# A change to a kernel

A Trainium2 kernel in raw Bass. Each change is traced through the code before it is run; then its result is given, and at the end why.

## The inputs

From the reference program:

~~~python
kernel_name = 'mk_macaron_d2_jaxref_r4_281ae0'
~~~

The reference program's inputs, by name, type and shape:

~~~text
L0_attn_x: float32 [16, 512, 256]
L0_attn_Wqkv: float32 [3, 768, 256]
L0_attn_bqkv: float32 [3, 768]
L0_attn_Wout: float32 [3, 256, 256]
L0_attn_bout: float32 [3, 256]
L0_ffn_W_up: float32 [1024, 256]
L0_ffn_W_down: float32 [256, 1024]
L0_ffn_W_q: float32 [512, 256]
L0_ffn_keys: float32 [4, 64, 2, 64]
L0_ffn_down_embed: float32 [1024, 256]
L0_ffn_up_embed: float32 [1024, 256]
L1_attn_Wq: float32 [256, 256]
L1_attn_Wk: float32 [256, 256]
L1_attn_Wv: float32 [256, 256]
L1_ffn_W_r: float32 [256, 256]
L1_ffn_W_k: float32 [256, 256]
L1_ffn_W_v: float32 [256, 256]
L1_ffn_mu_r: float32 [256]
L1_ffn_mu_k: float32 [256]
~~~

## The kernel

This version passes the check below. Parts that the changes do not touch are left out, as marked.

~~~python
import itertools
from contextlib import ExitStack
import numpy as np
import concourse.bass as bass
from concourse import mybir
from concourse.alu_op_type import AluOpType as ALU
ACT = mybir.ActivationFunctionType
AX = mybir.AxisListType
F32 = mybir.dt.float32
F32R = mybir.dt.float32r
P = 128
B, S, D = 16, 512, 256
N = B * S
DC = D // P
EPS = 1e-5
class Turn:
    def __init__(self, group, step, unroll):
        self.group, self.step, self.unroll = group + step // unroll if step // unroll else group, step % unroll, unroll
# ... lines 19 to 22 left out
    def exists(self, first=0, last=None):
        if not isinstance(self.group, int):
            return True
        n = self.group * self.unroll + self.step
        return n >= first and (last is None or n < last)
    def times(self, per, plus):
        return self.group * (self.unroll * per) + (self.step * per + plus)
    def rows(self, size, offset=0, count=None):
        return bass.ds(self.times(size, offset), size if count is None else count)
class Track:
    def __init__(self, sem, *marks, inc=1):
        self.sem, self.marks, self.inc = sem, marks, inc
    def mark(self, instruction, name=None):
        assert name is None or name in self.marks
        instruction.then_inc(self.sem, self.inc)
    def wait(self, engine, turn, name=None, alone=False):
        at = self.marks.index(name) + 1 if name else len(self.marks)
        n = len(self.marks) * self.inc
        engine.wait_ge(self.sem, turn.times(n, at * self.inc))
        if alone:
            engine.nop(nofuse=True)
# ... lines 44 to 106 left out
class Norm:
    def __init__(self, m, tiles, x_of, half):
        self.tiles, self.x_of, self.half = tiles, x_of, half
        self.bs, self.mv = m.sbuf("bs", 2, tiles, 6), m.sbuf("mv", 2, tiles, 2)
        self.ve, self.rstd = m.sbuf("ve", 2, tiles), m.sbuf("rstd", 2, tiles)
        self.d_ln = m.track("d_ln", "bn", "mv")
        self.g_ln = m.track("g_ln", "ve", "rstd")
        self.d_h = m.track("d_h")
    def statistics(self, dve, t):
        k, x = t.step % 2, self.x_of(t)
        for v in range(self.tiles):
            last = dve.bn_stats(self.bs[:, k, v, :], x[:, v, :])
        self.d_ln.mark(last, "bn")
        self.d_ln.wait(dve, t, "bn", alone=True)
        for v in range(self.tiles):
            last = dve.bn_aggr(self.mv[:, k, v, :], self.bs[:, k, v, :])
        self.d_ln.mark(last, "mv")
    def root(self, pool, t):
        k = t.step % 2
        self.d_ln.wait(pool, t, "mv", alone=True)
        self.g_ln.mark(pool.tensor_scalar(self.ve[:, k, :], self.mv[:, k, :, 1], EPS, None, ALU.add), "ve")
# ... lines 128 to 130 left out
    def scale(self, dve, t, h):
        k, x = t.step % 2, self.x_of(t)
        self.g_ln.wait(dve, t, "rstd")
        for v in range(self.tiles):
            last = dve.tensor_scalar(h[:, v, :], x[:, v, :], self.mv[:, k, v, 0:1],
# ... lines 136 to 140 left out
def row_tiles(a, t):
    return a[t.rows(S), :].rearrange("(v p) d -> p v d", p=P)
# ... lines 143 to 146 left out
V = 2
EC = EXPERTS // P
HALF = EC // 2
def expert_ffn(nc, name, src, dst, w):
    with ExitStack() as ctx:
# ... lines 152 to 222 left out
        norm = Norm(m, V, lambda t: xt[t.step % 4], half)
        shift, a_h = m.sbuf("shift", 2, 2, V), m.track("a_h")
        g_shift = m.track("g_shift", "product", "shift")
        t_hT, a_hT, d_hT = m.track("t_hT"), m.track("a_hT"), m.track("d_hT")
# ... lines 227 to 247 left out
        rows = lambda a, t: a[t.rows(V * P), :].rearrange("(v p) d -> p v d", p=P)
        first, end = Turn(0, 0, unroll), Turn(count // unroll - 1, unroll - 1, unroll)
        with nc.Block() as block:
            @block.sync
            def _(sp):
                def load(t):
                    k = t.step % 4
                    sp.dma_start(xt[k][:], rows(src, t)).then_inc(s_ld[k].sem, 16)
                def store(t):
                    k = t.step % 2
                    d_out.wait(sp, t, "1")
                    sp.dma_start(rows(dst, t), yt[k][:]).then_inc(s_st[k].sem, 16)
# ... lines 260 to 271 left out
            def _(pool):
# ... lines 273 to 301 left out
                def root(t):
                    k = t.step % 2
                    norm.root(pool, t)
                    norm.g_ln.wait(pool, t, "rstd")
                    g_shift.mark(pool.tensor_tensor(shift[:, k, 0, :], norm.mv[:, k, :, 0], norm.rstd[:, k, :], ALU.mult), "product")
                    g_shift.wait(pool, t, "product", alone=True)
# ... lines 308 to 340 left out
            def _(pe):
# ... lines 342 to 350 left out
                def similar(t, v):
                    if v == 0:
                        a_hT.wait(pe, t)
                        d_hT.wait(pe, t)
# ... lines 355 to 452 left out
            def _(act):
                def normed(t):
# ... lines 455 to 459 left out
                    for v in range(V):
                        last = act.activation(h[:, v, :], xt[t.step % 4][:, v, :], ACT.Identity,
                                              bias=shift[:, k, 1, v:v + 1], scale=norm.rstd[:, k, v:v + 1])
# ... lines 463 to 550 left out
            def _(dve):
                def front(t):
                    slot_wait(dve, s_ld, t)
                    norm.statistics(dve, t)
                def turned(t):
                    a_hT.wait(dve, t)
                    x = hT[t.step % 4]
                    d_hT.mark(dve.tensor_tensor(x[1][:].rearrange("p c n -> p (c n)"), p_sim[:],
                                                x[0][:].rearrange("p c n -> p (c n)").bitcast(F32),
                                                ALU.subtract))
                def maxes(t, v, picks):
                    if picks[0] == 0:
                        a_sim.wait(dve, t, str(v), alone=True)
# ... lines 564 to 573 left out
                def best(t, v):
                    g_cand.wait(dve, t, str(v), alone=True)
                    if (t - 1).exists():
                        a_te.wait(dve, t - 1, str(v), alone=True)
# ... lines 578 to 670 left out
def channel_mix(nc, name, src, dst, w):
    with ExitStack() as ctx:
        m = Memory(nc, ctx, name)
        T = S // P
# ... lines 675 to 689 left out
        norm = Norm(m, T, lambda t: xt[t.step % 4], half)
# ... lines 691 to 697 left out
        with nc.Block() as block:
# ... lines 699 to 724 left out
            def _(pool):
                pool.wait_ge(s_z, 2)
                norm.root(pool, Turn(0, 0, unroll))
                norm.root(pool, Turn(0, 1, unroll))
                def step(t):
                    if (t + 2).exists(last=count):
                        norm.root(pool, t + 2)
                turns(pool, count, unroll, step)
            @block.tensor
            def _(pe):
                pe.wait_ge(s_id, 16)
                def turn_h(t):
                    norm.d_h.wait(pe, t)
# ... lines 738 to 774 left out
                        turn_h(t + 1)
                    keys(t)
                    receptance(t)
                    values(t)
                turns(pe, count, unroll, step)
            @block.scalar
            def _(act):
                act.wait_ge(s_z, 1)
                def turned(t):
                    t_hT.wait(act, t)
                    if (t - 1).exists():
                        d_mix.wait(act, t - 1, "xr")
                    a_hT.mark(act.copy(hT[:, :, 1:], p_tr[:]))
                turned(Turn(0, 0, unroll))
                def step(t):
                    if (t + 1).exists(last=count):
                        turned(t + 1)
                    t_k.wait(act, t)
                    if (t - 1).exists():
                        t_v.wait(act, t - 1)
                    a_k.mark(act.activation(ks[:], p_k[:], ACT.Relu), "relu")
                    a_k.wait(act, t, "relu")
                    a_k.mark(act.activation(ks[:], ks[:], ACT.Square), "square")
                    t_r.wait(act, t)
                    if (t - 1).exists():
                        d_out.wait(act, t - 1, "rk")
                    a_r.mark(act.activation(rs[:], p_r[:], ACT.Sigmoid))
                turns(act, count, unroll, step)
            @block.vector
            def _(dve):
                dve.memset(hT[:, :, 0:1], 0.0).then_inc(s_z, 1)
                dve.memset(half[:], -0.5).then_inc(s_z, 1)
                def mix(t):
                    a_hT.wait(dve, t)
                    d_mix.mark(dve.tensor_tensor(diff[:], hT[:, :, 1:], hT[:, :, 0:S], ALU.subtract), "diff")
                    d_mix.wait(dve, t, "diff")
                    for n, out, free, mark in ((1, xk, t_k, "xk"), (0, xr, t_r, "xr")):
                        if (t - 2).exists():
                            free.wait(dve, t - 2)
                        for c in range(DC):
                            last = dve.scalar_tensor_tensor(out=out[t.step % 2][:, c, :], in0=diff[:, c, :], scalar=mu[:, n, c:c + 1],
                                                            in1=hT[:, c, 0:S], op0=ALU.mult, op1=ALU.add)
                        d_mix.mark(last, mark)
                def output(t):
                    t_v.wait(dve, t)
                    a_r.wait(dve, t)
                    if (t - 1).exists():
                        d_out.wait(dve, t - 1, "y")
                    d_out.mark(dve.tensor_tensor(rk[:], p_v[:], rs[:], ALU.mult), "rk")
                    d_out.wait(dve, t, "rk")
                    if (t - 2).exists():
                        slot_wait(dve, s_st, t - 2)
                    d_out.mark(dve.scalar_tensor_tensor(
                        out=yt[t.step % 2][:], in0=rk[:], scalar=0.5, in1=xt[t.step % 4][:],
                        op0=ALU.mult, op1=ALU.add), "y")
                def front(t):
                    slot_wait(dve, s_ld, t)
                    norm.statistics(dve, t)
                    if (t - 1).exists():
                        t_hT.wait(dve, t - 1)
                    norm.scale(dve, t, h)
                front(Turn(0, 0, unroll))
                dve.wait_ge(s_w, 16 * 5)
                mix(Turn(0, 0, unroll))
                front(Turn(0, 1, unroll))
                def step(t):
                    if (t + 1).exists(last=count):
                        mix(t + 1)
                    if (t + 2).exists(last=count):
                        front(t + 2)
                    output(t)
                turns(dve, count, unroll, step)
MH, HD = 16, D // 16
SLOT = 32
BR = 2
SEGS = S // P
BRANCH_WEIGHT = float(np.float32(1) / np.float32(3))
def dilated_attention(nc, name, src, dst, w):
    with ExitStack() as ctx:
        m = Memory(nc, ctx, name)
# ... lines 855 to 860 stand in the diff
        par, qs = m.sbuf("par", 2), m.sbuf("qs", 2)
        bqs = m.sbuf("bqs", 2, BR, DC)
        spread = m.sbuf("spread", DC, P)
        bvr = m.sbuf("bvr", BR, DC, P)
        bo, bos = m.sbuf("bo", BR, D), m.sbuf("bos", 3, D)
        ident, half = m.sbuf("ident", P), m.sbuf("half", 1)
        with ExitStack() as sub:
            load_split(nc, Memory(nc, sub, name + "w"),
                       [(w[n][br, c * P:(c + 1) * P, :], t[br][0][:, c, :], t[br][1][:, c, :], None)
                        for n, t in (("aq", wq), ("ak", wk), ("av", wv))
                        for br in range(BR) for c in range(DC)])
        xt = [m.sbuf(f"xt{k}", SEGS, D) for k in range(2)]
        xb = [m.sbuf(f"xb{k}", SEGS, D) for k in range(2)]
        yt = [m.sbuf(f"yt{k}", SEGS, D) for k in range(2)]
        h = m.sbuf("h", SEGS, D)
        hT = [[m.sbuf(f"hT{r}{k}", DC, S, dt=F32R) for k in "hl"] for r in range(2)]
        qz = [m.sbuf(f"qz{br}", DC, 2, S) for br in range(BR)]
        kT = [m.sbuf(f"kT{br}", DC, S) for br in range(BR)]
        va = [m.sbuf(f"va{br}", SEGS, MH // 2, 4, HD) for br in range(BR)]
        mneg = m.sbuf("mneg", QUAD, QUAD)
        z = [m.sbuf(f"z{k}", QUAD, QUAD) for k in range(2)]
        rz = m.sbuf("rz", SLOT)
        rzT = m.sbuf("rzT", P)
        ex = [m.sbuf(f"ex{k}", QUAD, QUAD, P) for k in range(2)]
        exT = [m.sbuf(f"exT{k}", QUAD, QUAD, P) for k in range(2)]
        rep = m.sbuf("rep", DC, P)
        oT = [[m.sbuf(f"oT{r}{br}", DC, S) for br in range(BR)] for r in range(2)]
        p_s = [m.psum(f"p_s{i}", QUAD, P) for i in range(QUAD)]
        p_t, p_pr = m.psum("p_t", QUAD, P), m.psum("p_pr", 512)
        p_e = [*p_s[0:QUAD - 1], p_t]
        p_vr, p_ox = m.psum("p_vr", 2, D), m.psum("p_ox", 2, D)
        p_v, p_rep = p_vr[:, 0, :], p_vr[:, 1, :].rearrange("p (c n) -> p c n", c=DC)
        p_o = p_ox[:, 0, :].rearrange("p (c n) -> p c n", c=DC)
        p_y, p_h = p_ox[:, 1, 0:P], p_ox[:, 1, P:2 * P]
        s_w, s_id, s_c, s_b = m.sem("s_w"), m.sem("s_id"), m.sem("s_c"), m.sem("s_b")
        rows, units = B, B * UR
        WEIGHT_DMAS = 7
        SETUP = 4
        quads = [str(b) for b in range(QUAD)]
        s_ld = [m.track(f"s_ld{k}", inc=16) for k in range(2)]
        s_st = [m.track(f"s_st{k}", inc=16) for k in range(2)]
        norm = Norm(m, SEGS, lambda r: xt[r.step % 2], half)
        g_xb = m.track("g_xb")
        parts = [str(b) for b in range(UR)]
        t_hT, d_hi, d_hT = (m.track(k, *parts) for k in ("t_hT", "d_hi", "d_hT"))
        t_qk, a_qk, t_v, a_v = (m.track(k) for k in ("t_qk", "a_qk", "t_v", "a_v"))
        t_s, d_max, a_ex, t_ex, d_ex = (m.track(k, *quads) for k in ("t_s", "d_max", "a_ex", "t_ex", "d_ex"))
        d_rz, t_rz, d_rzT = m.track("d_rz"), m.track("t_rz"), m.track("d_rzT")
        t_av, t_rep, a_rep, d_o = (m.track(k) for k in ("t_av", "t_rep", "a_rep", "d_o"))
        t_y, d_y = m.track("t_y", *parts), m.track("d_y", *parts)
        row_of = lambda t: Turn(t.group, t.step // UR, ROWS)
        ur_of = lambda t: t.step % UR
        first_unit, first_row = Turn(0, 0, ROWS * UR), Turn(0, 0, ROWS)
        last_unit = Turn(units // (ROWS * UR) - 1, ROWS * UR - 1, ROWS * UR)
        last_row = Turn(rows // ROWS - 1, ROWS - 1, ROWS)
        def evicted(e, t):
            u, r = ur_of(t), row_of(t)
            next_row, part = part_of(t)
            if next_row.exists(last=rows):
                d_hT.wait(e, next_row, str(part))
            if (r - 1).exists():
# ... lines 922 to 928 stand in the diff
            return a if br == 0 else a.rearrange("p (two k) -> p two k", two=2)
        def segment(a, br, j):
            if br == 0:
                return a[:, j * P:(j + 1) * P]
            return a.rearrange("p (k two) -> p two k", two=2)[:, j // 2, (j % 2) * P:(j % 2 + 1) * P]
        with nc.Block() as block:
            @block.sync
            def _(sp):
                def load(r):
                    sp.dma_start(xt[r.step % 2][:], row_tiles(src, r)).then_inc(s_ld[r.step % 2].sem, 16)
                load(first_row)
                sp.dma_start(ident[:], w["ident"]).then_inc(s_id, 16)
                for t, k in ((bq, "abq"), (bk, "abk"), (bv, "abv"), (par, "parity")):
                    sp.dma_start(t[:], w[k]).then_inc(s_w, 16)
                sp.dma_start(spread[0:SLOT], w["spread"]).then_inc(s_w, 16)
                sp.dma_start(bo[:].rearrange("p r d -> p (r d)"),
                             w["abo"].rearrange("(o r) d -> o (r d)", o=1).to_broadcast([P, BR * D])).then_inc(s_w, 16)
                sp.dma_start(wo[:], w["ao"].rearrange("r (c p) d -> p r c d", p=P)).then_inc(s_w, 16)
                load(first_row + 1)
                def store(r):
                    d_y.wait(sp, r)
                    sp.dma_start(row_tiles(dst, r), yt[r.step % 2][:]).then_inc(s_st[r.step % 2].sem, 16)
                def step(r):
                    if (r + 2).exists(last=rows):
                        norm.d_h.wait(sp, r)
                        g_xb.wait(sp, r)
                        load(r + 2)
                    if (r - 1).exists():
                        store(r - 1)
                turns(sp, rows, ROWS, step)
                store(last_row)
                for k in range(2):
                    sp.wait_ge(s_st[k].sem, 16 * (rows // 2))
            @block.gpsimd
            def _(pool):
                pool.wait_ge(s_c, 1)
                def biased(r):
                    slot_wait(pool, s_ld, r)
                    if (r - 2).exists():
                        d_y.wait(pool, r - 2)
                    for v in range(SEGS):
                        last = pool.tensor_tensor(xb[r.step % 2][:, v, :], xt[r.step % 2][:, v, :], bos[:, 2, :], ALU.add)
                    g_xb.mark(last)
                def scale(r):
                    k = r.step % 2
                    norm.g_ln.wait(pool, r, "rstd", alone=True)
                    if (r - 1).exists():
                        t_hT.wait(pool, r - 1, "7", alone=True)
                    for v in range(SEGS):
                        last = pool.tensor_scalar(h[:, v, :], xt[k][:, v, :], norm.mv[:, k, v, 0:1],
                                                  norm.rstd[:, k, v:v + 1], ALU.subtract, ALU.mult)
                    norm.d_h.mark(last)
                for r in (first_row, first_row + 1):
                    norm.root(pool, r)
                    scale(r)
                pool.wait_ge(s_b, 4)
                biased(first_row)
                def step(t):
# ... lines 987 to 993 stand in the diff
                turns(pool, units, ROWS * UR, step)
            @block.tensor
            def _(pe):
                pe.wait_ge(s_id, 16)
                def turn_h(r, b):
                    norm.d_h.wait(pe, r)
                    v, c = b // DC, b % DC
                    t_hT.mark(pe.transpose(p_h, h[:, v, c * P:(c + 1) * P], ident[:]), str(b))
                def project(t, c):
                    br, j, r = ur_of(t) // SEGS, t.step % SEGS, row_of(t)
                    if c == 0:
                        if br == 0 and j == 0:
                            d_hT.wait(pe, r, "7")
                        if (t - 1).exists():
                            a_qk.wait(pe, t - 1)
                    x, wt, i = hT[r.step % 2], (wq, wk)[j // DC][br], j % DC
                    last = matmul_split(pe, p_pr[:], [a[:, c, i * P:(i + 1) * P] for a in wt],
                                        [a[:, c, :] for a in x], c == 0, c == DC - 1)
                    if c == DC - 1:
                        t_qk.mark(last)
                def value(t):
                    br, j, r = ur_of(t) // SEGS, t.step % SEGS, row_of(t)
                    x = hT[r.step % 2]
                    if (t - 1).exists():
                        a_v.wait(pe, t - 1)
                    for c in range(DC):
                        last = matmul_split(pe, p_v, [segment(a[:, c, :], br, j) for a in x],
                                            [a[:, c, :] for a in wv[br]], c == 0, c == DC - 1)
                    t_v.mark(last)
                def scores(t):
                    br, j = ur_of(t) // SEGS, t.step % SEGS
                    if j == 0:
                        a_qk.wait(pe, t + (SEGS - 1))
                    if (t - 1).exists():
                        a_ex.wait(pe, t - 1, "3")
                        d_ex.wait(pe, t - 1, "2")
                    for c in range(DC):
                        for e in range(2):
                            for i in range(QUAD):
                                lanes = slice(i * SLOT, (i + 1) * SLOT)
                                mm = pe.matmul(p_s[i][:, 2 * c + e, :], qz[br][lanes, c, e, j * P:(j + 1) * P],
                                               kT[br][lanes, c, j * P:(j + 1) * P], start=True, stop=True)
                                if (c, e) == (DC - 1, 1):
                                    t_s.mark(mm, str(i))
                def turn_ex(t, i):
                    a_ex.wait(pe, t, str(i))
                    if i == QUAD - 1 and (t - 1).exists():
                        d_rzT.wait(pe, t - 1)
                    for n in range(QUAD):
                        last = pe.transpose(p_e[i][:, n, :], ex[t.step % 2][:, i, n, :], ident[:])
                    t_ex.mark(last, str(i))
                def turn_rz(t):
                    d_rz.wait(pe, t)
                    d_ex.wait(pe, t, "3")
                    t_rz.mark(pe.transpose(p_t[0:SLOT, 0, :], rz[:], ident[:]))
                def attend(t):
                    br, j = ur_of(t) // SEGS, t.step % SEGS
                    d_ex.wait(pe, t, "3")
                    a_v.wait(pe, t)
                    if (t - 1).exists():
                        d_o.wait(pe, t - 1)
                    evicted(pe, t)
                    for c in range(DC):
                        for odd in range(2):
                            for b in range(QUAD):
                                lhs = va[br][:, j, QUAD * c + b, 2 * odd:2 * odd + 2, :].rearrange("p a d -> p (a d)")
                                last = pe.matmul(p_o[SLOT * b:SLOT * (b + 1), c, :], lhs, exT[t.step % 2][:, b, 2 * c + odd, :],
                                                 start=odd == 0, stop=odd == 1)
                    t_av.mark(last)
                def repeat(t):
                    d_rzT.wait(pe, t)
                    if (t - 1).exists():
                        a_rep.wait(pe, t - 1)
                    if (t + 1 + SEGS).exists(last=units):
                        a_v.wait(pe, t + 1 + SEGS)
                    for c in range(DC):
                        last = pe.matmul(p_rep[:, c, :], spread[0:SLOT, c, :], rzT[0:SLOT, :], start=True, stop=True)
                    t_rep.mark(last)
                def put_out(r, b):
                    v, k = b // 2, b % 2
                    for br in range(BR):
                        for c in range(DC):
                            last = pe.matmul(p_y, oT[r.step % 2][br][:, c, v * P:(v + 1) * P], wo[:, br, c, k * P:(k + 1) * P],
                                             start=br == c == 0, stop=(br, c) == (BR - 1, DC - 1))
                    t_y.mark(last, str(b))
                for b in range(UR):
                    if b:
                        d_hT.wait(pe, first_row, str(b - 1))
                    turn_h(first_row, b)
                pe.wait_ge(s_w, 16 * WEIGHT_DMAS)
                pe.wait_ge(s_c, SETUP)
                d_hT.wait(pe, first_row, "7")
                for br in range(BR):
                    for c in range(DC):
                        last = pe.matmul(p_ox[:, 1, :], bvr[:, br, c, :], wo[:, br, c, :],
                                         start=br == c == 0, stop=(br, c) == (BR - 1, DC - 1))
                last.then_inc(s_b, 1)
                for j in range(SEGS):
# ... lines 1092 to 1103 stand in the diff
                    before, ahead = (t - 1).exists(), (t + SEGS).exists(last=units)
# ... lines 1105 to 1113 stand in the diff
                    turn_ex(t, 0)
                    if before:
                        attend(t - 1)
                        repeat(t - 1)
# ... lines 1118 to 1124 stand in the diff
                        put_out(r - 1, u)
                turns(pe, units, ROWS * UR, step)
                turn_ex(last_unit, 3)
                turn_rz(last_unit)
                attend(last_unit)
                repeat(last_unit)
                d_o.wait(pe, last_unit)
                for b in range(UR):
                    if b:
                        d_y.wait(pe, last_row, str(b - 1))
                    put_out(last_row, b)
            @block.scalar
            def _(act):
                def project(t):
                    br, j = ur_of(t) // SEGS, t.step % SEGS
                    t_qk.wait(act, t)
                    c = j % DC
                    if j < DC:
                        for e in range(2):
                            last = act.activation(placed(qz[br][:, c, e, :], br), natural(p_pr[:], br), ACT.Identity,
                                                  bias=bqs[:, e, br, c:c + 1], scale=qs[:, e:e + 1])
                    else:
                        last = act.activation(placed(kT[br][:, c, :], br), natural(p_pr[:], br), ACT.Identity,
                                              bias=bk[:, br, c:c + 1])
                    a_qk.mark(last)
                def value(t):
                    br, j = ur_of(t) // SEGS, t.step % SEGS
                    t_v.wait(act, t)
                    a_v.mark(act.copy(va[br][:, j, :, 0:4:3, :], p_v.rearrange("p (h two d) -> p h two d", two=2, d=HD)))
                def exps(t, quads):
                    if quads[0] == 0 and (t - 2).exists():
                        t_ex.wait(act, t - 2, "3")
                    for i in quads:
                        d_max.wait(act, t, str(i))
                        for n in range(QUAD):
                            last = act.activation(ex[t.step % 2][:, i, n, :], p_s[i][:, n, :], ACT.Exp,
                                                  bias=mneg[:, i, n:n + 1], accum_out=z[t.step % 2][:, i, n:n + 1])
                        a_ex.mark(last, str(i))
                def repeat(t):
                    t_rep.wait(act, t)
                    if (t - 1).exists():
                        d_o.wait(act, t - 1)
                    a_rep.mark(act.copy(rep[:], p_rep))
                act.wait_ge(s_c, SETUP)
# ... lines 1169 to 1174 stand in the diff
                    if ahead:
                        value(t + SEGS)
# ... lines 1177 to 1184 stand in the diff
            def _(dve):
                dve.memset(half[:], -0.5).then_inc(s_c, 1)
                dve.memset(rz[:], 0.0)
                for br in range(BR):
                    last = dve.memset(va[br][:, :, :, 1:3, :], 0.0)
                last.then_inc(s_c, 1)
                def turn_h(r, b):
                    v, c = b // DC, b % DC
                    t_hT.wait(dve, r, str(b))
                    hi, lo = (x[:, c, v * P:(v + 1) * P] for x in hT[r.step % 2])
                    d_hi.mark(dve.tensor_copy(hi, p_h), str(b))
                    d_hi.wait(dve, r, str(b))
                    d_hT.mark(dve.tensor_tensor(lo, p_h, hi.bitcast(F32), ALU.subtract), str(b))
                def maximum(t, i):
                    t_s.wait(dve, t, str(i))
                    d_max.mark(dve.tensor_reduce(mneg[:, i, :], p_s[i][:], AX.X, ALU.max, negate=True), str(i))
                def turned(t, i):
                    t_ex.wait(dve, t, str(i))
                    if i == 0 and (t - 2).exists():
                        t_av.wait(dve, t - 2)
                    d_ex.mark(dve.tensor_copy(exT[t.step % 2][:, i, :, :], p_e[i][:]), str(i))
                def inverse(t):
                    a_ex.wait(dve, t, "3")
                    if (t - 1).exists():
                        t_rz.wait(dve, t - 1)
                    d_rz.mark(dve.reciprocal(rz[:, 0:MH], z[t.step % 2][:].rearrange("p i n -> p (i n)")))
                def turned_rz(t):
                    t_rz.wait(dve, t)
                    if (t - 1).exists():
                        t_rep.wait(dve, t - 1)
                    d_rzT.mark(dve.tensor_copy(rzT[0:SLOT, :], p_t[0:SLOT, 0, :]))
                def divide(t):
                    br, j = ur_of(t) // SEGS, t.step % SEGS
                    r = row_of(t)
                    a_rep.wait(dve, t)
                    to = oT[r.step % 2][br]
                    if br == 0:
                        to = to[:, :, j * P:(j + 1) * P]
                    else:
                        to = to[:].rearrange("p c (k two) -> p c two k", two=2)[:, :, j // 2, (j % 2) * P:(j % 2 + 1) * P]
                    d_o.mark(dve.tensor_tensor(to, p_o, rep[:], ALU.mult))
                def put_out(r, b):
                    v, cols = b // 2, slice(b % 2 * P, (b % 2 + 1) * P)
                    t_y.wait(dve, r, str(b))
                    if b == 0:
                        g_xb.wait(dve, r)
                        if (r - 2).exists():
                            slot_wait(dve, s_st, r - 2)
                    d_y.mark(dve.scalar_tensor_tensor(out=yt[r.step % 2][:, v, cols], in0=p_y, scalar=BRANCH_WEIGHT,
                                                      in1=xb[r.step % 2][:, v, cols], op0=ALU.mult, op1=ALU.add), str(b))
                def evict(t):
                    u, r = ur_of(t), row_of(t)
                    next_row, part = part_of(t)
                    if next_row.exists(last=rows):
                        t_hT.wait(dve, next_row, str(part))
                    if (r - 1).exists():
                        t_y.wait(dve, r - 1, str(u))
                    if (t - 1).exists():
                        divide(t - 1)
                    if next_row.exists(last=rows):
                        turn_h(next_row, part)
                    if (r - 1).exists():
                        put_out(r - 1, u)
                def statistics(r):
                    slot_wait(dve, s_ld, r)
                    norm.statistics(dve, r)
                def half_statistics(r, k):
                    slot_wait(dve, s_ld, r)
                    for v in (2 * k, 2 * k + 1):
# ... lines 1254 to 1263 stand in the diff
                    turn_h(first_row, b)
                dve.wait_ge(s_w, 16 * WEIGHT_DMAS)
                dve.tensor_copy(bvr[:], bv[:].unsqueeze(3).to_broadcast([P, BR, DC, P]))
                dve.tensor_scalar(qs[:], par[:], HD ** -0.5, None, ALU.mult).then_inc(s_c, 1)
                dve.tensor_tensor(bos[:, 0, :], bo[:, 0, :], bo[:, 1, :], ALU.add).then_inc(s_b, 1)
                dve.wait_ge(s_c, SETUP - 1)
                for e in range(2):
                    last = dve.tensor_scalar(bqs[:, e], bq[:], qs[:, e:e + 1], None, ALU.mult)
                last.then_inc(s_c, 1)
                dve.wait_ge(s_b, 2)
# ... lines 1274 to 1280 stand in the diff
                    before = (t - 1).exists()
                    if before:
                        evict(t - 1)
                        inverse(t - 1)
                    maximum(t, 0)
# ... lines 1286 to 1298 stand in the diff
                evict(last_unit)
                inverse(last_unit)
                turned(last_unit, 3)
                turned_rz(last_unit)
                divide(last_unit)
                for b in range(UR):
                    put_out(last_row, b)
UNSEEN = 1e-9
NB = S // P
def batch_attention(nc, name, src, dst, w):
    scratch = {k: nc.dram_tensor(f"{name}_{k}", (P, B * DC * S), F32, kind="Internal").ap() for k in "qkv"}
    project(nc, name + "p", src, scratch, w)
    attend_batch(nc, name + "s", src, dst, scratch, w)
def project(nc, name, src, scratch, w):
    with ExitStack() as ctx:
        m = Memory(nc, ctx, name)
        wq, wk, wv = ([m.sbuf(f"w{n}{k}", DC, D, dt=F32R) for k in "hl"] for n in "qkv")
        with ExitStack() as sub:
            load_split(nc, Memory(nc, sub, name + "w"),
                       [(w[n][c * P:(c + 1) * P, :], t[0][:, c, :], t[1][:, c, :], None)
                        for n, t in (("bq", wq), ("bk", wk), ("bv", wv)) for c in range(DC)])
        ident, half = m.sbuf("ident", P), m.sbuf("half", 1)
        xt = [m.sbuf(f"xt{k}", NB, D) for k in range(4)]
        h = m.sbuf("h", NB, D)
        hT = [[m.sbuf(f"hT{r}{k}", DC, S, dt=F32R) for k in "hl"] for r in range(2)]
        qT = [m.sbuf(f"qT{k}", DC, S) for k in range(2)]
        kT = [m.sbuf(f"kT{k}", DC, S) for k in range(2)]
        vs = [m.sbuf(f"vs{k}", NB, D) for k in range(2)]
        p_tr, p_q, p_k, p_v = (m.psum(k, DC, S) for k in ("p_tr", "p_q", "p_k", "p_v"))
        s_w, s_c = m.sem("s_w"), m.sem("s_c")
        s_ld = [m.track(f"s_ld{k}", inc=16) for k in range(4)]
        s_q, s_k, s_v = ([m.track(f"s_{n}{k}", inc=16) for k in range(2)] for n in "qkv")
        norm = Norm(m, NB, lambda t: xt[t.step % 4], half)
        t_hT, a_hT, d_hT = m.track("t_hT"), m.track("a_hT"), m.track("d_hT")
        t_q, t_k, t_v = m.track("t_q"), m.track("t_k"), m.track("t_v")
        a_q, a_k, d_v = m.track("a_q"), m.track("a_k"), m.track("d_v")
        count, unroll = B, 8
        first = Turn(0, 0, unroll)
        with nc.Block() as block:
            @block.sync
            def _(sp):
                sp.dma_start(ident[:], w["ident"]).then_inc(s_w, 16)
                def load(t):
                    sp.dma_start(xt[t.step % 4][:], row_tiles(src, t)).then_inc(s_ld[t.step % 4].sem, 16)
                for n in range(3):
                    load(first + n)
                def step(t):
                    if (t + 3).exists(last=count):
                        if (t - 1).exists():
                            norm.d_h.wait(sp, t - 1)
                        load(t + 3)
                    cols = bass.ds(t.times(DC * S, 0), DC * S)
                    for n, written, buf, sems in (("q", a_q, qT, s_q), ("k", a_k, kT, s_k), ("v", d_v, vs, s_v)):
                        written.wait(sp, t)
                        sp.dma_start(scratch[n][:, cols], buf[t.step % 2][:].rearrange("p a b -> p (a b)")
                                     ).then_inc(sems[t.step % 2].sem, 16)
                turns(sp, count, unroll, step)
                for k in range(2):
                    for sems in (s_q, s_k, s_v):
                        sp.wait_ge(sems[k].sem, 16 * (count // 2))
            @block.gpsimd
            def _(pool):
                pool.wait_ge(s_c, 1)
                norm.root(pool, first)
                def step(t):
                    if (t + 1).exists(last=count):
                        norm.root(pool, t + 1)
                turns(pool, count, unroll, step)
            @block.tensor
            def _(pe):
                pe.wait_ge(s_w, 16)
                def turn_h(t):
                    norm.d_h.wait(pe, t)
                    if (t - 1).exists():
                        d_hT.wait(pe, t - 1)
                    for v in range(NB):
                        for c in range(DC):
                            last = pe.transpose(p_tr[:, c, v * P:(v + 1) * P], h[:, v, c * P:(c + 1) * P], ident[:])
                    t_hT.mark(last)
                turn_h(first)
                def step(t):
                    x = hT[t.step % 2]
                    a_hT.wait(pe, t)
                    d_hT.wait(pe, t)
# ... lines 1383 to 1429 left out
            def _(dve):
                dve.memset(half[:], -0.5).then_inc(s_c, 1)
                def front(t):
                    slot_wait(dve, s_ld, t)
                    norm.statistics(dve, t)
                    if (t - 1).exists():
                        t_hT.wait(dve, t - 1)
                    norm.scale(dve, t, h)
                def turned(t):
                    a_hT.wait(dve, t)
                    x = hT[t.step % 2]
                    d_hT.mark(dve.tensor_tensor(x[1][:], p_tr[:], x[0][:].bitcast(F32), ALU.subtract))
# ... lines 1442 to 1690 left out
~~~

## The check

Each version is built for the chip and then run in the instruction-level simulator with its race detector on. The run must end, and the outputs must be finite and agree with the reference within bounds. A version can fail by a data race, a semaphore race, a deadlock, NaN or inf, wrong values, a read of memory that it has not written, or a refusal by the build. The simulator fills memory that was never written with NaN and refuses most reads of bytes that still belong to an earlier tile.

## Change 1, to the kernel above

~~~diff
--- before.py
+++ after.py
@@ -855,6 +855,8 @@
         UR = BR * SEGS
         QUAD = 4
         ROWS = 8
+        AHEAD = SEGS + 1
+        EARLY = SEGS - 1
         wq, wk, wv = ([[m.sbuf(f"w{n}{br}{k}", DC, D, dt=F32R) for k in "hl"] for br in range(BR)] for n in "qkv")
         wo = m.sbuf("wo", BR, DC, D)
         bq, bk, bv = (m.sbuf(k, BR, DC) for k in ("bq", "bk", "bv"))
@@ -922,7 +924,7 @@
                 d_y.wait(e, r - 1, str(u))
         def part_of(t):
             u, r = ur_of(t), row_of(t)
-            return (r + 1, u + SEGS) if u < SEGS else (r + 2, u - SEGS)
+            return (r + 1, u + UR - EARLY) if u < EARLY else (r + 2, u - EARLY)
         def natural(a, br):
             return a if br == 0 else a.rearrange("p (k two) -> p two k", two=2)
         def placed(a, br):
@@ -987,7 +989,6 @@
                     u, r = ur_of(t), row_of(t)
                     if u == 2 and (r + 2).exists(last=rows):
                         norm.root(pool, r + 2)
-                    if u == 3 and (r + 2).exists(last=rows):
                         scale(r + 2)
                     if u == 7 and (r + 1).exists(last=rows):
                         biased(r + 1)
@@ -1092,12 +1093,14 @@
                     for c in range(DC):
                         project(first_unit + j, c)
                     value(first_unit + j)
+                for c in range(DC):
+                    project(first_unit + SEGS, c)
                 pe.wait_ge(s_b, 4)
-                for b in range(SEGS):
+                for b in range(UR - EARLY):
                     if b:
                         d_hT.wait(pe, first_row + 1, str(b - 1))
                     turn_h(first_row + 1, b)
-                d_hT.wait(pe, first_row + 1, "3")
+                d_hT.wait(pe, first_row + 1, str(UR - EARLY - 1))
                 def step(t):
                     u, r = ur_of(t), row_of(t)
                     next_row, part = part_of(t)
@@ -1105,9 +1108,10 @@
                     scores(t)
                     if before:
                         turn_ex(t - 1, 3)
+                    if (t + AHEAD).exists(last=units):
+                        project(t + AHEAD, 0)
+                        project(t + AHEAD, 1)
                     if ahead:
-                        project(t + SEGS, 0)
-                        project(t + SEGS, 1)
                         value(t + SEGS)
                     if before:
                         turn_rz(t - 1)
@@ -1118,7 +1122,7 @@
                     turn_ex(t, 1)
                     turn_ex(t, 2)
                     if not before:
-                        d_hT.wait(pe, first_row + 1, "3")
+                        d_hT.wait(pe, first_row + 1, str(UR - EARLY - 1))
                     if next_row.exists(last=rows):
                         turn_h(next_row, part)
                     if (r - 1).exists():
@@ -1169,6 +1173,7 @@
                 for j in range(SEGS):
                     project(first_unit + j)
                     value(first_unit + j)
+                project(first_unit + SEGS)
                 def step(t):
                     ahead = (t + SEGS).exists(last=units)
                     exps(t, (0, 1))
@@ -1177,8 +1182,8 @@
                     exps(t, (2, 3))
                     if (t - 1).exists():
                         repeat(t - 1)
-                    if ahead:
-                        project(t + SEGS)
+                    if (t + AHEAD).exists(last=units):
+                        project(t + AHEAD)
                 turns(act, units, ROWS * UR, step)
                 repeat(last_unit)
             @block.vector
@@ -1254,10 +1259,11 @@
                         last = dve.bn_stats(norm.bs[:, r.step % 2, v, :], xt[r.step % 2][:, v, :])
                     if k:
                         norm.d_ln.mark(last, "bn")
-                        norm.d_ln.wait(dve, r, "bn", alone=True)
-                        for v in range(SEGS):
-                            last = dve.bn_aggr(norm.mv[:, r.step % 2, v, :], norm.bs[:, r.step % 2, v, :])
-                        norm.d_ln.mark(last, "mv")
+                def means(r):
+                    norm.d_ln.wait(dve, r, "bn", alone=True)
+                    for v in range(SEGS):
+                        last = dve.bn_aggr(norm.mv[:, r.step % 2, v, :], norm.bs[:, r.step % 2, v, :])
+                    norm.d_ln.mark(last, "mv")
                 statistics(first_row)
                 statistics(first_row + 1)
                 for b in range(UR):
@@ -1274,7 +1280,7 @@
                 dve.tensor_tensor(bos[:, 1, :], p_ox[:, 1, :], bos[:, 0, :], ALU.add).then_inc(s_b, 1)
                 dve.wait_ge(s_b, 3)
                 dve.tensor_scalar(bos[:, 2, :], bos[:, 1, :], BRANCH_WEIGHT, None, ALU.mult).then_inc(s_b, 1)
-                for b in range(SEGS):
+                for b in range(UR - EARLY):
                     turn_h(first_row + 1, b)
                 def step(t):
                     u, r = ur_of(t), row_of(t)
@@ -1286,13 +1292,17 @@
                     if before:
                         turned(t - 1, 3)
                     maximum(t, 1)
+                    if u == 1 and (r + 2).exists(last=rows):
+                        half_statistics(r + 2, 0)
+                    if u == 2 and (r + 2).exists(last=rows):
+                        means(r + 2)
                     if before:
                         turned_rz(t - 1)
                     maximum(t, 2)
                     maximum(t, 3)
                     turned(t, 0)
-                    if u < 2 and (r + 2).exists(last=rows):
-                        half_statistics(r + 2, u)
+                    if u == 1 and (r + 2).exists(last=rows):
+                        half_statistics(r + 2, 1)
                     turned(t, 1)
                     turned(t, 2)
                 turns(dve, units, ROWS * UR, step)
~~~

### Trace

1. Hunks in order.
 - Constants: `AHEAD` = 5, `EARLY` = 3 (`SEGS` 4, `UR` 8).
 - `part_of`: units 0..2 turn parts 5..7 of row r+1; units 3..7 turn parts 0..4 of row r+2.
 - Pool: `scale(r + 2)` moves from u=3 to u=2, writing `h`.
 - PE prologue: one more `project` (unit 4); five turned parts of row 1 instead of four.
 - PE step: `project(t + 5)` replaces `project(t + 4)`; touches `p_pr`, `t_qk`.
 - PE wait at t=0: part "4".
 - ACT prologue and step: the matching `project`; touches `qz`, `kT`, `a_qk`.
 - DVE: `means` split from `half_statistics`; prologue turns five parts; both halves now run at u=1, `means` at u=2; touches `bs`, `mv`, `d_ln`.

2. Part counts. Row 0 turns 0..7, row 1 turns 0..4 in the prologue. At t=0,1,2 (row 0) `(r + 1, u + UR - EARLY)` gives parts 5,6,7 of row 1. At t=3..7 it gives row 2, parts 0..4; at t=8,9,10 row 2, parts 5,6,7. So `t_hT`, `d_hi` and `d_hT` are marked in sequence without a gap, and the waits count correctly. At the end, row 14 u>=3 and row 15 name row 16 or 17, which `exists(last=rows)` rejects on PE, in `evicted` and in `evict` alike.

3. Is row 1 ready in the prologue? `turn_h(first_row + 1, b)` waits `norm.d_h` of row 1; Pool's second `scale` waits `t_hT` row 0 "7", already issued. DVE's loop has the same range, 5. PE's waits are "0".."3" between turns and then "4". The counts match.

4. Does the new projection overwrite `qz` or `kT` while they are being read? There is one copy per branch. Unit (r+1,0), branch 0, is now projected at step u=3 of row r, in which `scores` still reads `qz[0]` and `kT[0]` for j=3. ACT writes them at the end of its step, after `exps(t, (0, 1))` and `exps(t, (2, 3))`. Those wait `d_max` 0..3, and each `d_max` follows `t_s` on the last score matmul of its lane group. So all of the u=3 scores are complete before ACT writes. At u=7 the target is branch 1 unit 4, with the same chain. Units 5..7 at u=0..2 go to branch 1, whose previous scores ended at u=7 of the row before. The distance 5 is the largest these buffers allow, and it holds.

5. In the other direction, do scores see their projections? `a_qk.wait(pe, t + (SEGS - 1))` at j=0, for t=0, needs units 0..3, from the prologue. For t=4 it needs units 4..7: unit 4 in the prologue, units 5, 6 and 7 at steps 0, 1 and 2. ACT and PE issue the same unit sequence: 0..4, then t+5 while below 128. No unit is skipped or repeated, so `a_qk` and `t_qk` stay in step.

6. Does `project(t + 5)` deadlock? At u=3 it waits `d_hT` row r+1 "7". That comes from DVE `evict(t - 1)` at the head of its u=3 step. The needs are `t_hT` (r+1,"7") and `t_y` (r-1,"2"), both from PE step u=2, and `divide(t - 2)`, whose `a_rep` follows PE's `repeat(t - 2)` in step u=2. Nothing there needs PE's step u=3. The other wait, `a_qk` of t+4, is met by ACT at the end of step t-1, from PE's projection of step t-1. No cycle.

7. `p_pr`: ACT's reads of unit t+4 end with `a_qk`, which PE waits for at c=0 before writing unit t+5. It is a whole 512-column bank that the other tensors do not use.

8. hT reuse. Part 0 of row r+2 goes into `hT[r % 2]`, turned by PE at u=3 and written by DVE in `evict` at step u=4. Remaining readers of row r: `project` of unit 7 at step u=2, and `value(t + SEGS)` of unit 7 at step u=3. In step u=3 `value` is issued before `turn_h(next_row, part)`. DVE writes only after `t_hT.wait(dve, next_row, str(part))`. The Trainium skill's TensorE page states that matmuls start and complete in program order. Also, `repeat(t - 1)` waits `a_v` of t+4 before that turn, so the value matmul is known complete. Does `value` of row r+1 see all parts? It starts at u=4, after PE's wait on "7" at u=3.

9. `h` reuse. `scale(r + 2)` at u=2 waits `t_hT.wait(pool, r - 1, "7", alone=True)` with its r being r+2, thus row r+1 part 7. PE issues that in step u=2, needing only row r+1's older `d_h`. PE's u=3 turn then waits `d_h` of r+2. Pool blocks at u=2 until late in PE's u=2 step; its next duty is u=7. Closed, with no cycle.

10. Statistics. SP's `load(r + 2)` follows `store(r - 2)`, which needs `d_y` (r-2,"7"), written by DVE at the start of row r, u=0; and `g_xb` of r, which follows that same `d_y`. DVE now waits `s_ld` at u=1, one step later than before. The load does not depend on anything after that.

11. `bs` and `mv`. Half 0 precedes half 1 in the u=1 step; half 1 marks "bn". `means` at u=2 waits "bn" with `alone=True`, then marks "mv", so each row still makes two marks in order. Can `bn_aggr` overwrite `mv[k]` under Pool's `scale(r)`? SP waited `norm.d_h` of r before the load, and DVE waited on the load, so those reads are over. Do the first bn_stats precede the aggregate? The single mark on the last of them is the `Norm.statistics` pattern, and the Trainium skill's VectorE page has an instruction start only once the pipe has emptied, unless it is not held. An explicit wait on the last one follows.

12. Can DVE at u=2 and Pool lock up? `root` waits "mv", which sits after `maximum(t, 1)` and `turned(t - 1, 3)`. These need PE scores and `turn_ex(t - 1, 3)`, neither needing Pool's row r+2 result. First Pool-dependent PE wait is at u=3.

13. The shared `p_ox` bank. In step t PE writes `p_o` for t-1, then `p_h`, then `p_y`. DVE's `evict(t)` waits `t_hT` and `t_y` first, then reads. PE's next `attend` waits `d_o` and `evicted`. The renumbered parts use the same function on both sides, so no bank conflict opens. At t=0 PE waits "4" before turning part 5.

14. Tile sizes are unchanged, there are no new operand kinds, and `means` is defined before its use. The body of `turns` is left out, but 16 rows at 8 per group give two groups.

15. Weighing: no fault found. The riskiest new accesses are ACT's write of `qz[0]` in the same step as the last scores, closed by the `d_max.wait(act, t, str(i))` waits, and DVE's earlier write of `hT[r % 2]`, closed by `t_hT.wait(dve, next_row, str(part))` after `value`. The version is expected to pass.

Verdict before the run: it passes the check (chance of passing: 88 in 100).

### Result

The version failed with a data race.

~~~text
PsumBankConflict: PSUM bank conflict (core 0): PE WRITE(a1_p_vr) and the earlier Activation READ(a1_p_vr) both use PSUM bank 6, partitions 0-31, and nothing orders them: the earlier instruction is Activation instruction #3672 and engine PE is only synchronized with Activation instructions through #3671.
Prior Instruction I-29932 : ACT TensorCopy wait:S[a1_d_o]>=121 out=[dt.float32@a1_rep_set:[[256, 128], [1, 256]]] in=[dt.float32@a1_p_vr_set+256:[[512, 128], [1, 256]]]  update:S[a1_a_rep]++1
Current Instruction I-26005 :  PE Matmult wait:S[a1_a_v]>=127 out=[dt.float32@a1_p_vr_set:[[512, 128], [1, 256]]] in=[dt.float32r@a1_wv1l_set:[[512, 128], [1, 256]], dt.float32r@a1_hT1h_set+257:[[1024, 128], [2, 128]]] start_tensor_calc=True stop_tensor_calc=False tile_size=(128, 128) tile_position=(0, 0) 
~~~

## Trying a fix

PE's matmul writes `p_v` after waiting `a_v` >= 127, so it is `value` of unit 127, issued at t=123. ACT's earlier copy waits `d_o` >= 121, so it is `repeat` of unit 121, reading `p_rep` in the same bank 6 during ACT step 122. Before the change, `project(t + SEGS)` at t=123 waited `a_qk` of unit 126, which ACT marks after that copy. Now `if (t + AHEAD).exists(last=units):` rejects unit 128 at t=123, while `value(t + SEGS)` still runs. Its `a_v` wait, and the `a_ex` wait in `scores`, cover only older ACT work. A repair must order ACT's `repeat(t - 2)` before `value(t + SEGS)`. A direct `a_rep` wait in PE's step does so, without a dummy projection. The printed `repeat` already carries its own waits for the opposite direction.

~~~diff
--- before.py
+++ after.py
@@ -1113,4 +1113,6 @@
                         project(t + AHEAD, 1)
                     if ahead:
+                        if (t - 2).exists():
+                            a_rep.wait(pe, t - 2)
                         value(t + SEGS)
                     if before:
~~~

At t=123 the wait asks for `a_rep` of unit 121, exactly the copy named. PE issued `repeat` of that unit in step 122, so ACT needs nothing from step 123 and no deadlock arises. The next `a_rep` increment depends on PE's later `repeat(t - 1)`, so the count cannot race. Earlier steps already had this order through `a_qk`. The remaining risk is a second fault in the last steps or a left-out line; no other lost order is apparent. Chance of passing: 91 in 100.

The patched version passed the check.

The run confirms that ordering ACT's `repeat(t - 2)` before `value(t + SEGS)` is enough for the check; the patched version was not run on a chip. The added `a_rep` wait cures the fault. It keeps `AHEAD`: at t=2 to 122 `project(t + AHEAD, 0)` has already waited past that copy, so there it repeats an order, and only at t=123 does it supply one.

## Why change 1 failed

The deciding rule comes from the message and the Trainium skill's PSUM page: two engines must not use one bank and quadrant at once, even at disjoint columns. `p_v` and `p_rep` are such disjoint halves. In the passing kernel `project(t + SEGS)` and `value(t + SEGS)` shared the guard `ahead`, so the cover always came with the write. A run on the chip could go wrong too: an overlap raises `PSUM_COLLISION` and returns wrong data.

The trace in hindsight. Step 7 treated `project` as guarding only `p_pr`, and no step visited `p_vr`. Step 13 checked the bank of `p_ox` but not its neighbour, declared on the same line. Step 5 wrote "then t+5 while below 128" and concluded that no unit is skipped, without asking what `value(t + SEGS)` loses on the one trip where it runs without `project`. Step 15 was therefore wrong to find no fault: the riskiest access was PE's write of `p_v` at t=123, not the writes of `qz[0]` and `hT[r % 2]` that it named.

The assumption was that a shifted `project` took away only its own dependency. The printed line that splits `p_vr` into `p_v` and `p_rep`, the two different guards and ACT's order of `repeat` before `project` show the loss. The wait on `a_v` in PE's `repeat` already shows the opposite direction of this bank being guarded.

Step 11 also leaned on the VectorE pipe emptying; the VectorE page it cites warns that this does not make a read after write safe. The printed wait on "bn", which the step also named, is what orders `bn_aggr`.

To carry over. When a pipelined call is moved further ahead and gets its own end guard, list the waits inside it that also covered its neighbours, and run the trip where the neighbour still executes and the moved call does not. Check every PSUM bank shared by two views for that trip.
